# A change to a kernel

A Trainium2 kernel in raw Bass. Each change is traced through the code before it is run; then its result is given, and at the end why.

## The inputs

From the reference program:

~~~python
kernel_name = 'mk_prb_d1_jaxref_r4_421ae0'
_drawn_inputs = setup_inputs
def setup_inputs(seed: int=0):
    np.random.seed(seed)
    _w = jnp.asarray
    def _L0_attn_setup():
        import jax, jax.numpy as jnp
        import numpy as np
        D_MODEL = 256
        N_HEADS = 16
        HEAD_DIM = D_MODEL // N_HEADS
        BUCKET = 64
        key = jax.random.key(seed)
        k1, k2, k3 = jax.random.split(key, 3)
        B, T = (4, 1024)
        x = jax.random.normal(k1, (B, T, D_MODEL), dtype=jnp.float32)
        W_qkv = jax.random.normal(k2, (3 * D_MODEL, D_MODEL), dtype=jnp.float32) * D_MODEL ** (-0.5)
        W_out = jax.random.normal(k3, (D_MODEL, D_MODEL), dtype=jnp.float32) * D_MODEL ** (-0.5)
        return {'x': x, 'W_qkv': W_qkv, 'W_out': W_out}
    _L0_attn_in = _L0_attn_setup()
    def _L0_ffn_setup():
        import jax, jax.numpy as jnp
        import numpy as np
        BLOCK = 16
        _GRID = jnp.array([0.0, 0.5, 1.0, 1.5, 2.0, 3.0, 4.0, 6.0], dtype=jnp.float32)
        _MID = jnp.array([0.25, 0.75, 1.25, 1.75, 2.5, 3.5, 5.0], dtype=jnp.float32)
        def fp4_quant_dequant(x):
            shape = x.shape
            xb = x.reshape(shape[:-1] + (shape[-1] // BLOCK, BLOCK))
            scale = jnp.max(jnp.abs(xb), axis=-1, keepdims=True) / 6.0
            scale = jnp.maximum(scale, jnp.float32(1e-12))
            xn = xb / scale
            idx = jnp.searchsorted(_MID, jnp.abs(xn))
            q = _GRID[idx] * jnp.sign(xn) * scale
            return q.reshape(shape)
        def fp4_linear(x, w):
            xq = fp4_quant_dequant(x)
            wq = fp4_quant_dequant(w)
            return jnp.einsum('bsk,nk->bsn', xq, wq)
        key = jax.random.key(seed)
        k1, k2, k3, k4 = jax.random.split(key, 4)
        H, I = (256, 704)
        x = jax.random.normal(k1, (4, 1024, H), dtype=jnp.float32)
        w_gate = jax.random.normal(k2, (I, H), dtype=jnp.float32) * 0.02
        w_up = jax.random.normal(k3, (I, H), dtype=jnp.float32) * 0.02
        w_down = jax.random.normal(k4, (H, I), dtype=jnp.float32) * 0.02
        return {'x': x, 'w_gate': w_gate, 'w_up': w_up, 'w_down': w_down}
    _L0_ffn_in = _L0_ffn_setup()
    _d = {'L0_attn_x': _L0_attn_in['x'], 'L0_attn_W_qkv': _L0_attn_in['W_qkv'], 'L0_attn_W_out': _L0_attn_in['W_out'], 'L0_ffn_w_gate': _L0_ffn_in['w_gate'], 'L0_ffn_w_up': _L0_ffn_in['w_up'], 'L0_ffn_w_down': _L0_ffn_in['w_down']}
    _x0 = _d['L0_attn_x']
    _d['L0_attn_x'] = jax.random.normal(jax.random.fold_in(jax.random.key(seed), 1), (8, 2048, 256), dtype=_x0.dtype)
    del _x0
    return _d
def setup_inputs(seed=0):
    import zlib
    import numpy as np
    out = dict(_drawn_inputs(seed))
    spreads = {}
    factors = {}
    for name, (base, spread) in spreads.items():
        noise = np.random.default_rng([zlib.crc32(name.encode()), seed]).standard_normal(out[name].shape)
        drawn = base * np.exp(spread * noise) if base else spread * noise
        out[name] = jnp.asarray(drawn.astype(out[name].dtype))
    for name, factor in factors.items():
        out[name] = (out[name] * factor).astype(out[name].dtype)
    return out
~~~

## The kernel

This version passes the check below. Parts that the changes do not touch are left out, as marked.

~~~python
import concourse.bass as bass
from concourse import mybir
from contextlib import ExitStack
def linear_attention_fp4_ffn_block(nc, x, wqkv_t, wout_t, wgate, wup, wdown, out):
    fp32, fp16, bf16, i32, u16 = mybir.dt.float32, mybir.dt.float16, mybir.dt.bfloat16, mybir.dt.int32, mybir.dt.uint16
    ALU = mybir.AluOpType
    ACT = mybir.ActivationFunctionType
    AX = mybir.AxisListType
    ABSMAX = bass.bass_isa.ReduceOp.absmax
    P = 128
    NTOK, D = x.shape
    NT = NTOK // P
    NP = NT // 2
    HEADS, HD = 16, 16
    BUCKET = 64
    SEQ = 2048
    SEQ_TILES = SEQ // BUCKET
    KC = D // P
    HG = 2
    HH = HEADS // (2 * HG)
    VW = HH * HD
    CW = VW + HH
    SW = CW + HH
    F = wgate.shape[0]
    FH = F // 2
    BL = 16
    XB, FB = D // BL, F // BL
    HT = 2 * F // P
    FC = F // P
    FR = F - FC * P
    WR = 8
    WP = F // WR
    XS = 2.0 ** 11
    EPS = 1e-5
    SIX = 1.0 / 6.0
    TINY = 1e-12
    MSQ = float((0.185 * 2.0 ** 22) ** 0.5)
    MROUND = 563.0 * 8192.0 + 4096.0
    SIX_TIE = SIX * (1.0 + 2.5 * 2.0 ** -23)
    TIE = 1.0 - 2.0 ** -22
# ... lines 41 to 47 stand in the diff
        def sb(name, shape, dt=fp32):
            return ctx.enter_context(nc.sbuf_tensor(name, shape, dt))
        def pb(name):
            return ctx.enter_context(nc.psum_tensor(name, [P, 512], fp32))
        def sem(name):
            return ctx.enter_context(nc.semaphore(name))
        raw_qkv = sb("raw_qkv", [P, KC, 3 * D])
        raw_out = sb("raw_out", [P, KC, D])
        raw_gate = sb("raw_gate", [WP, WR, D])
        raw_up = sb("raw_up", [WP, WR, D])
        raw_down = sb("raw_down", [P, KC, F])
        w_qkv = sb("w_qkv", [P, 2, KC, 3 * D], fp16)
        w_out = sb("w_out", [P, 2, KC, D], fp16)
        w_gate = sb("w_gate", [P, 2, KC, F], fp16)
        w_up = sb("w_up", [P, 2, KC, F], fp16)
        w_down_cat = sb("w_down_cat", [P, HT, D], fp16)
# ... lines 64 to 69 left out
        q_cols = sb("q_cols", [P, KC, 3 * F], fp16)
# ... lines 71 to 82 left out
        ident16 = sb("ident16", [P, P], fp16)
# ... lines 84 to 89 left out
        xring = sb("xring", [P, XCH, 2, D])
# ... lines 91 to 118 left out
        xq_s = sb("xq_s", [P, 2, 2, D], fp16)
        xqt = sb("xqt", [P, 2, 2, D], fp16)
# ... lines 121 to 132 left out
        hq_s = q_flat[:, 0:4 * F].rearrange("p (t k) -> p t k", t=2)
        hqt = q_flat[:, 4 * F:4 * F + 2 * HT * P].rearrange("p (t m k) -> p t m k", t=2, k=P)
# ... lines 135 to 142 left out
        tr16 = trp[:, 0:2 * P].bitcast(fp16)
# ... lines 144 to 168 left out
        q_max = sem("q_max")
        q_shift = sem("q_shift")
        q_exp = sem("q_exp")
        kv_done = sem("kv_done")
        qt_tr = sem("qt_tr")
        qt_done = sem("qt_done")
        ctx_done = sem("ctx_done")
        snap_done = sem("snap_done")
        num_done = sem("num_done")
        att_step = sem("att_step")
        att_tr = sem("att_tr")
        att_split = sem("att_split")
# ... lines 181 to 194 stand in the diff
        o_step = sem("o_step")
        x_dram = x.rearrange("(q s n t p) d -> q n s p t d", s=2, t=2, p=BUCKET, n=SEQ_TILES // 2)
        out_dram = out.rearrange("(q s n t p) d -> q n s p t d", s=2, t=2, p=BUCKET, n=SEQ_TILES // 2)
        def after(t, per=1, nth=None):
            nth = per if nth is None else nth
            if isinstance(t, int):
                return 0 if t < 0 else NT * per if t >= NT else t * per + nth
            return t * per + nth
        def begun(t):
            return not isinstance(t, int) or t >= 0
        def is_tile(t):
            return not isinstance(t, int) or 0 <= t < NT
        def pairs_of(ap):
            return ap.rearrange("p (o b i) -> p o b i", o=1, i=1).broadcast_to([P, BL // 2, ap.shape[1], 2])
        def twice(ap):
            return ap.rearrange("p (b i) -> p b i", i=1).broadcast_to([P, ap.shape[1], 2])
        def over_pairs(ap):
            return ap.rearrange("p (o c) -> p o c", o=1).broadcast_to([P, BL // 2, ap.shape[1]])
        block = ctx.enter_context(nc.Block())
        @block.sync
        def _(sp):
            step_rows = WP // (BL // 2)
            for done, dst, src in ((w_in[0], raw_gate, wgate), (w_in[1], raw_up, wup)):
                rows = src.rearrange("(o i p b) k -> o p b i k", i=2, p=step_rows, b=WR // 2)
                for o in range(BL // 2):
                    sp.dma_start(dst[o * step_rows:(o + 1) * step_rows, :, :].rearrange("p (b i) k -> p b i k", i=2),
                                 rows[o]).then_inc(done, 16)
            for done, dst, src in ((w_in[2], raw_down, wdown.rearrange("(c p) k -> p c k", p=P)),
                                   (w_in[3], raw_qkv, wqkv_t.rearrange("(c p) n -> p c n", p=P)),
                                   (w_in[4], raw_out, wout_t.rearrange("(c p) n -> p c n", p=P))):
                sp.dma_start(dst[:, :, :], src).then_inc(done, 16)
            SP_N = SEQ_TILES // 2
            halves = [slice(s * BUCKET, (s + 1) * BUCKET) for s in range(2)]
            def load(q, n):
                i = q * SP_N + n
                if not isinstance(i, int) or i >= 1:
# ... lines 231 to 236 stand in the diff
                i = q * SP_N + n
# ... lines 238 to 261 stand in the diff
            nc.gpsimd.memset(ident32[:, :], 0.0).then_inc(pool_zero, 1)
            nc.gpsimd.memset(mask[:, :, :], 1.0).then_inc(pool_zero, 1)
            nc.gpsimd.memset(neg_half[:, :], -0.5).then_inc(pool_zero, 1)
            nc.gpsimd.memset(zeros16[:, :], 0.0).then_inc(pool_zero, 1)
            nc.gpsimd.memset(vaug[:, :, :, :, :, :], 0.0).then_inc(pool_zero, 1)
            nc.gpsimd.memset(var_mul[:, :], 1.0 / D * XS ** -2).then_inc(pool_zero, 1)
            nc.gpsimd.memset(var_add[:, :], EPS * XS ** -2).then_inc(pool_zero, 1)
            pool.wait_ge(pool_zero, 7)
            nc.gpsimd.affine_select(out=ident32[:, :], in_=ident32[:, :], compare_op=ALU.not_equal, fill=1.0,
                                    base=0, pattern=[[-1, P]], channel_multiplier=1).then_inc(pool_zero, 1)
            for i, (cols, pat) in enumerate(((mask[:, :, 0:VW].rearrange("p f (h e) -> p f h e", e=HD), [[-VW, 2], [-HD, HH], [0, HD]]),
                                             (mask[:, :, VW:CW], [[-VW, 2], [-HD, HH]]))):
                nc.gpsimd.affine_select(out=cols, in_=cols, compare_op=ALU.is_ge, fill=0.0, base=0,
                                        pattern=pat, channel_multiplier=1).then_inc(pool_zero, 1)
                pool.wait_ge(pool_zero, 9 + 2 * i)
                nc.gpsimd.affine_select(out=cols, in_=cols, compare_op=ALU.is_ge, fill=0.0, base=HD - 1,
                                        pattern=[[-step, n] for step, n in pat], channel_multiplier=-1).then_inc(pool_zero, 1)
            pool.wait_ge(pool_zero, 12)
            nc.gpsimd.tensor_copy(ident16[:, :], ident32[:, :]).then_inc(consts, 1)
# ... lines 281 to 284 left out
            nc.gpsimd.tensor_tensor(minus16[:, :], zeros16[:, 0:P], ident16[:, :], ALU.subtract).then_inc(minus_ready, 1)
# ... lines 286 to 290 left out
            def rstd_of(t, par):
# ... lines 292 to 294 left out
                if begun(t - 2):
# ... lines 296 to 308 left out
            def step(n, d):
                k, par, odd = 2 * n + d, d, 1 - d
# ... lines 311 to 313 left out
            for n, (w, dst) in enumerate(((raw_qkv, w_qkv), (raw_out, w_out))):
# ... lines 315 to 328 left out
            with pool.Fori(2, NP - 2) as n:
                for d in range(2):
                    step(n, d)
            for n in range(NP - 2, NP + 2):
# ... lines 333 to 335 left out
        def _(act):
# ... lines 337 to 339 left out
            def high_rows(m):
                act.wait_ge(mat_step[m], 9)
                nc.scalar.activation(q_rows[0:WP, m, 0, :].rearrange("p (x b i) -> p x b i", i=2, b=XB),
                                     mat_mid[m][:, :].rearrange("p (x i b) -> p x b i", i=2, b=XB), ACT.Copy).then_inc(mat_hi[m], 1)
            def copy_rows(m):
                for part in range(2):
                    for c in range(KC):
# ... lines 347 to 349 left out
                        nc.scalar.activation((w_gate, w_up)[m][:, part, c, :].rearrange("k (p r) -> k r p", r=WR),
                                             src.rearrange("k (r p) -> k r p", r=WR), ACT.Copy).then_inc(prep_ev, 1)
            def mean_waits(n, d):
# ... lines 353 to 356 left out
                if begun(t - 1):
                    act.wait_ge(squares_done, after(t - 1))
                if begun(t - 2):
                    act.wait_ge(rstd_step, after(t - 2, 4))
            def mean_of(n, d):
# ... lines 362 to 364 left out
                nc.scalar.activation(scratch[:, :], xring[:, (n + d // 2) % XCH, d % 2, :], ACT.Copy, scale=-1.0 / D,
# ... lines 366 to 370 left out
            def squares_of(n, d):
# ... lines 372 to 374 left out
                nc.scalar.activation(scratch[:, :], xring[:, (n + d // 2) % XCH, d % 2, :], ACT.Square,
                                     bias=neg_mean[:, d % 2, :], accum_out=squares[:, d % 2, :])\
                    .then_inc(squares_done, 1)
            def normalise_waits(t):
# ... lines 379 to 381 left out
                if begun(t - 2):
                    act.wait_ge(xnt_tr, after(t - 2))
                if begun(t - 2):
                    act.wait_ge(xq_step, after(t - 2, 8, 6))
            def normalise(n, d):
                if not is_tile(2 * n + d):
                    return
                nc.scalar.activation(xn[:, d % 2, :], xring[:, (n + d // 2) % XCH, d % 2, :], ACT.Identity,
                                     bias=shift[:, d % 2, :], scale=rstd[:, d % 2, :]).then_inc(xn_done, 1)
            def split_xnt(t, par, part):
                if not is_tile(t):
                    return
                act.wait_ge((xnt_tr, xnt_less)[part], after(t))
                if part == 0 and begun(t - 2):
                    act.wait_ge(qkv_done, after(t - 2))
                nc.scalar.activation(xnt[:, par, part, :], tr32, ACT.Copy).then_inc(xnt_split, 1)
            def exp_k(t, par):
# ... lines 399 to 404 left out
                for s in range(2):
                    rows = slice(s * BUCKET, (s + 1) * BUCKET)
                    nc.scalar.activation(vaug[rows, par, :, :, s, 0:VW].rearrange("p g f e -> p (g f) e"),
                                         kv[rows, D:2 * D].rearrange("p (o e) -> p o e", e=VW), ACT.Copy,
                                         scale=2.0 ** -19).then_inc(kv_done, 1)
            def exp_q(t, par):
# ... lines 411 to 413 left out
                if begun(t - 2):
                    act.wait_ge(qt_tr, after(t - 2))
                nc.scalar.activation(qexp[:, par, :], qsh[:, par, :], ACT.Exp, scale=c_q[:, :]).then_inc(q_exp, 1)
            def copy_qt(t, par):
                if not is_tile(t):
                    return
                act.wait_ge(qt_tr, after(t))
                if begun(t - 2):
                    act.wait_ge(num_done, after(t - 2))
                nc.scalar.activation(qt[:, par, :], tr32, ACT.Copy).then_inc(qt_done, 1)
            def split_att(t, par, part):
                if not is_tile(t):
                    return
                act.wait_ge((att_tr, att_less)[part], after(t))
# ... lines 428 to 441 stand in the diff
                act.wait_ge(gu_done, after(t, 2, half + 1))
                if begun(t - 1):
# ... lines 444 to 478 stand in the diff
            step(-2, 0)
            step(-2, 1)
            for n, (w, dst) in enumerate(((raw_qkv, w_qkv), (raw_out, w_out))):
                act.wait_ge(factors, 8)
                nc.scalar.activation(dst[:, 0, :, :], w[:, :, :], ACT.Copy, scale=wscale[:, n:n + 1]).then_inc(proj_hi, 1)
                nc.scalar.activation(w[:, :, :], w[:, :, :], ACT.Copy, scale=wscale[:, n:n + 1]).then_inc(proj_hi, 1)
            step(-1, 0)
            high_rows(0)
            magic_w(2)
            copy_rows(0)
            high_rows(1)
# ... lines 490 to 492 left out
            for i, (dst, parts) in enumerate(((w_down_cat[:, 0:4, :], P), (w_down_cat[:, 4:8, :], P),
# ... lines 494 to 497 left out
                nc.scalar.activation(dst, src.rearrange("k (m n) -> k m n", n=D), ACT.Copy).then_inc(prep_ev, 1)
# ... lines 499 to 501 left out
            with act.Fori(2, NP - 2) as n:
                for d in range(2):
                    step(n, d)
            for n in range(NP - 2, NP + 2):
# ... lines 506 to 508 left out
        def _(dve):
# ... lines 510 to 559 left out
            def shift_q(t, par):
# ... lines 561 to 563 left out
                if begun(t - 2):
# ... lines 565 to 569 left out
            def snapshot(t):
# ... lines 571 to 573 left out
                if begun(t - 1):
# ... lines 575 to 579 left out
            def attention(t, par, part):
# ... lines 581 to 583 left out
                if part == 0:
                    dve.wait_ge(num_done, after(t))
                    if begun(t - 1):
# ... lines 587 to 595 left out
                if part == 3:
                    dve.wait_ge(att_step, after(t, 4, 3))
                    if begun(t - 2):
# ... lines 599 to 603 left out
            def gate_h(t, half, par):
# ... lines 605 to 607 left out
                if begun(t - 1):
# ... lines 609 to 612 left out
            def times_up(t, half, par):
# ... lines 614 to 616 left out
                if begun(t - 2):
                    dve.wait_ge(hq_step, after(t - 2, 14, 8))
                nc.vector.tensor_tensor(h[:, par, half * FH:(half + 1) * FH], ga[:, half, :],
                                        unit[(par + half) % 2][1][:, 0:FH], ALU.mult).then_inc(h_done, 1)
            def block_max_h(t, par):
# ... lines 622 to 624 left out
                nc.vector.tensor_reduce(hblk[:, 0, :], h[:, par, :].rearrange("p (o b i) -> p b o i", b=FB, i=2), AX.XY, ALU.max,
                                        apply_absolute_value=True).then_inc(hq_step, 1)
            def block_max_x(t, par):
# ... lines 628 to 630 left out
                nc.vector.tensor_reduce(xblk[:, 0, :], xn[:, par, :].rearrange("p (b j) -> p b j", j=BL), AX.X, ALU.max,
                                        apply_absolute_value=True).then_inc(xq_step, 1)
            def block_scales(t, par, u, upar):
                do_h, do_x = is_tile(t), is_tile(u)
                if do_x:
                    dve.wait_ge(xq_step, after(u, 8, 1))
                    nc.vector.tensor_scalar(xblk[:, 1, :], xblk[:, 0, :], SIX_TIE * 2.0 ** 11, XS * TINY * 2.0 ** 11, ALU.mult, ALU.max)\
                        .then_inc(xq_step, 1)
                if do_h:
                    dve.wait_ge(hq_step, after(t, 14, 1))
                    nc.vector.tensor_scalar(hblk[:, 1, :], hblk[:, 0, :], SIX_TIE, h_floor[:, :], ALU.mult, ALU.max)\
                        .then_inc(hq_step, 1)
                if do_x:
                    dve.wait_ge(xq_step, after(u, 8, 2))
                    nc.vector.reciprocal(xblk[:, 2, :], xblk[:, 1, :]).then_inc(xq_step, 1)
                if do_h:
                    dve.wait_ge(hq_step, after(t, 14, 2))
                    nc.vector.tensor_reduce(hrow[:, 0, :], hblk[:, 1, :], AX.X, ALU.max).then_inc(hq_step, 1)
                if do_h:
                    nc.vector.reciprocal(hblk[:, 2, :], hblk[:, 1, :]).then_inc(hq_step, 1)
                    dve.wait_ge(hq_step, after(t, 14, 3))
                    nc.vector.tensor_scalar(hrow[:, 1, :], hrow[:, 0, :], 2.0 ** -23, None, ALU.mult)\
                        .then_inc(hq_step, 1)
                if do_x:
                    nc.vector.tensor_copy(xs_hi[:, :].rearrange("p (b i) -> p b i", i=2), twice(xblk[:, 1, :])).then_inc(xq_step, 1)
                if do_h:
                    dve.wait_ge(hq_step, after(t, 14, 5))
                    nc.vector.reciprocal(hrow[:, 2, :], hrow[:, 1, :]).then_inc(hq_step, 1)
                if do_x:
                    dve.wait_ge(xq_step, after(u, 8, 4))
                    nc.vector.tensor_tensor(xs_lo[:, :].rearrange("p (b i) -> p b i", i=2), twice(xblk[:, 1, :]),
                                            xs_hi[:, :].rearrange("p (b i) -> p b i", i=2), ALU.subtract).then_inc(xq_step, 1)
                if do_h:
                    dve.wait_ge(hq_step, after(t, 14, 6))
                    nc.vector.tensor_scalar(hs_hi[:, :].rearrange("p (b i) -> p b i", i=2), twice(hblk[:, 1, :]), hrow[:, 2, :], None, ALU.mult)\
                        .then_inc(hq_step, 1)
            def over_scales_h(t, par):
                if not is_tile(t):
                    return
                dve.wait_ge(hq_step, after(t, 14, 4))
                if begun(t - 1):
                    dve.wait_ge(hq_step, after(t - 1, 14, 9))
                rows = lambda ap: ap.rearrange("p (o b i) -> p o b i", b=FB, i=2)
                nc.vector.tensor_tensor(rows(hv[:, :]), rows(h[:, par, :]), pairs_of(hblk[:, 2, :]), ALU.mult)\
                    .then_inc(hq_step, 1)
            def over_scales_x(t, par):
                if not is_tile(t):
                    return
                dve.wait_ge(xq_step, after(t, 8, 3))
                if begun(t - 1):
                    dve.wait_ge(xq_round, after(t - 1, 3, 1))
                nc.vector.tensor_tensor(xv[:, :].rearrange("p (o b i) -> p o b i", b=XB, i=2),
                                        xn[:, par, :].rearrange("p (b o i) -> p o b i", b=XB, i=2),
                                        pairs_of(xblk[:, 2, :]), ALU.mult).then_inc(xq_step, 1)
            def round_h(t, part):
                if not is_tile(t):
                    return
                if part == 0:
                    dve.wait_ge(hq_step, after(t, 14, 8))
                    nc.vector.tensor_scalar(hw[:, :], hv[:, :].bitcast(u16)[:, 1:2 * F:2], 1, None, ALU.bitwise_or)\
                        .then_inc(hq_step, 1)
                if part == 1:
                    dve.wait_ge(hq_step, after(t, 14, 9))
                    nc.vector.tensor_scalar(hu[:, :], hw[:, :].bitcast(bf16), 2.0 ** -14, None, ALU.mult)\
                        .then_inc(hq_step, 1)
                if part == 2:
                    dve.wait_ge(hq_step, after(t, 14, 10))
                    if begun(t - 1):
                        dve.wait_ge(hq_step, after(t - 1, 14))
                    nc.vector.tensor_scalar(hq[:, :], hu[:, :].bitcast(u16), GRID16, -GRID16, ALU.add, ALU.add)\
                        .then_inc(hq_step, 1)
            def round_x(t, part):
                if not is_tile(t):
                    return
                if part == 0:
                    dve.wait_ge(xq_step, after(t, 8, 6))
# ... lines 707 to 709 left out
                    dve.wait_ge(xq_round, after(t, 3, 1))
                    nc.vector.tensor_scalar(xu[:, :], xw[:, :].bitcast(bf16), 2.0 ** -3, None, ALU.mult)\
                        .then_inc(xq_round, 1)
                if part == 2:
                    dve.wait_ge(xq_round, after(t, 3, 2))
                    if begun(t - 1):
                        dve.wait_ge(xq_step, after(t - 1, 8))
                    nc.vector.tensor_scalar(xq[:, :], xu[:, :].bitcast(u16), GRID16, -GRID16, ALU.add, ALU.add)\
                        .then_inc(xq_round, 1)
            def scale_h(t, par, part):
                if not is_tile(t):
                    return
# ... lines 722 to 728 stand in the diff
                if not is_tile(t):
                    return
                rows = lambda ap: ap.rearrange("p (o c) -> p o c", c=2 * XB)
# ... lines 732 to 738 stand in the diff
                    .then_inc(xq_step, 1)
            def row_factor(t, par):
                if not is_tile(t):
                    return
                dve.wait_ge(hq_step, after(t, 14, 7))
                nc.vector.scalar_tensor_tensor(hs_lo[:, :].rearrange("p (b i) -> p b i", i=2), twice(hblk[:, 1, :]), hrow[:, 2, :],
                                               hs_hi[:, :].rearrange("p (b i) -> p b i", i=2), ALU.mult,
                                               ALU.subtract).then_inc(hq_step, 1)
                if begun(t - 2):
                    dve.wait_ge(o_step, after(t - 2, 2))
                nc.vector.tensor_scalar(c_row[:, par, :], hrow[:, 1, :], c_d[:, :], None, ALU.mult)\
                    .then_inc(c_row_done, 1)
            def add_up(n, d, part):
                t = 2 * n + d
                if not is_tile(t):
                    return
                here = xring[:, (n + d // 2) % XCH, d % 2, :]
                if part == 0:
                    dve.wait_ge(proj_done, after(t))
                    if begun(t - 2):
                        dve.wait_ge(o_step, after(t - 2, 2))
                    nc.vector.scalar_tensor_tensor(osum[:, d % 2, :], attp, c_o[:, :], here, ALU.mult, ALU.add)\
                        .then_inc(o_step, 1)
                else:
                    dve.wait_ge(o_step, after(t, 2, 1))
                    dve.wait_ge(c_row_done, after(t))
                    nc.vector.scalar_tensor_tensor(here, downp, c_row[:, d % 2, :], osum[:, d % 2, :], ALU.mult,
                                                   ALU.add).then_inc(o_step, 1)
            def step(n, d):
                k, par, odd = 2 * n + d, d, 1 - d
                block_max_x(k + 2, par)
                scale_x(k + 1, odd)
                block_max_h(k - 1, odd)
                block_scales(k - 1, odd, k + 2, par)
                max_q(k + 1, odd)
                over_scales_h(k - 1, odd)
                shift_q(k + 1, odd)
                add_up(n, d - 3, 0)
                round_h(k - 1, 0)
                over_scales_x(k + 2, par)
                round_h(k - 1, 1)
                add_up(n, d - 3, 1)
                round_h(k - 1, 2)
                gate_h(k, 0, par)
                row_factor(k - 1, odd)
                round_x(k + 2, 0)
                times_up(k, 0, par)
                round_x(k + 2, 1)
                attention(k, par, 0)
                scale_h(k - 1, odd, 0)
                scale_h(k - 1, odd, 1)
# ... lines 790 to 847 left out
            down = [mat_mid[2][:, c * F:(c + 1) * F].rearrange("p (o i b) -> p o b i", i=2, b=FB) for c in range(KC)]
            cols = lambda c, i: q_cols[:, c, i * F:(i + 1) * F].rearrange("p (o b i) -> p o b i", i=2, b=FB)
            for i in range(2):
                for c in range(KC):
                    nc.vector.tensor_copy(cols(c, i), down[c]).then_inc(mat_hi[2], 1)
            dve.wait_ge(mat_hi[2], KC)
            for c in range(KC):
# ... lines 855 to 859 left out
            with dve.Fori(2, NP - 2) as n:
                for d in range(2):
                    step(n, d)
            for n in range(NP - 2, NP + 2):
# ... lines 864 to 866 left out
        def _(pe):
            pe.wait_ge(consts, 7)
            pe.wait_ge(minus_ready, 1)
            def clear_context():
                nc.tensor.matmul(ctxp[:, 0:2 * HG * CW], zeros16[:, 0:P], zeros16[:, :], start=True, stop=True,
                                 skip_group_check=True).then_inc(ctx_done, 1)
            def three_passes(outs, stat_hi, stat_lo, hi, lo, first, last):
                for o, m in zip(outs, hi):
                    nc.tensor.matmul(o, stat_hi, m, start=first, stop=False)
                for o, m in zip(outs, lo):
                    nc.tensor.matmul(o, stat_hi, m, start=False, stop=False)
                for o, m in zip(outs, hi):
                    end = nc.tensor.matmul(o, stat_lo, m, start=False, stop=last)
                return end
            def transpose_xn(t, par):
# ... lines 882 to 893 stand in the diff
                last.then_inc(xnt_tr, 1)
            def less_xn(t, par):
                if not is_tile(t):
                    return
                pe.wait_ge(xnt_split, after(t, 2, 1))
                nc.tensor.matmul(tr32, minus16[:, :], xnt[:, par, 0, :], start=False, stop=True, skip_group_check=True)\
                    .then_inc(xnt_less, 1)
            def project_qkv(t, par):
                if not is_tile(t):
                    return
                pe.wait_ge(xnt_split, after(t, 2))
                if begun(t - 2):
                    pe.wait_ge(h_done, after(t - 2, 2, 1))
                outs = (unit[par][0][:, :], unit[par][1][:, 0:D])
                for c in range(KC):
                    hi, lo = ((w_qkv[:, s, c, D:3 * D], w_qkv[:, s, c, 0:D]) for s in range(2))
                    last = three_passes(outs, xnt[:, par, 0, c * P:(c + 1) * P], xnt[:, par, 1, c * P:(c + 1) * P],
                                        hi, lo, c == 0, c == KC - 1)
                last.then_inc(qkv_done, 1)
            def transpose_q(t, par):
                if not is_tile(t):
# ... lines 915 to 922 stand in the diff
                last.then_inc(qt_tr, 1)
            def bucket(t, par, clears):
                if not is_tile(t):
                    return
                pe.wait_ge(snap_done, after(t))
                pe.wait_ge(qt_done, after(t))
                if begun(t - 1):
                    pe.wait_ge(att_step, after(t - 1, 4))
                for g in range(HG):
                    for s in range(2):
                        rows = slice(s * BUCKET, (s + 1) * BUCKET)
                        last = nc.tensor.matmul(nump[rows, g * 2 * SW:(g + 1) * 2 * SW],
                                                qt[:, par, g * P + s * BUCKET:g * P + (s + 1) * BUCKET],
                                                snap[:, g, s, :, :].rearrange("p f c -> p (f c)"), start=True, stop=True)
                last.then_inc(num_done, 1)
                if clears:
                    clear_context()
                    return
                pe.wait_ge(kv_done, after(t, 3))
                for g in range(HG):
                    for f in range(2):
                        last = nc.tensor.matmul(ctxp[f * VW:(f + 1) * VW, g * 2 * CW:(g + 1) * 2 * CW],
                                                kexp[:, par, g * P + f * VW:g * P + (f + 1) * VW],
                                                vaug[:, par, g, f, :, :].rearrange("p s c -> p (s c)"),
                                                start=False, stop=False, skip_group_check=True)
                last.then_inc(ctx_done, 1)
            def transpose_att(t, par):
# ... lines 950 to 958 stand in the diff
                last.then_inc(att_tr, 1)
            def less_att(t, par):
                if not is_tile(t):
                    return
# ... lines 963 to 982 stand in the diff
                elif 0 in chunks:
                    pe.wait_ge(q_shift, after(t + 1))
                    pe.wait_ge(kv_done, after(t + 1, 3))
                cols = slice(half * FH, (half + 1) * FH)
                for c in chunks:
                    hi, lo = ((w_gate[:, s, c, cols], w_up[:, s, c, cols]) for s in range(2))
                    last = three_passes((gate[:, 0:FH], up[:, 0:FH]), xqt[:, par, 0, c * P:(c + 1) * P],
# ... lines 990 to 1011 stand in the diff
                pe.wait_ge(att_split, after(t, 2))
                if begun(t - 1):
                    pe.wait_ge(o_step, after(t - 1, 2))
                for c in range(KC):
                    three_passes((attp,), att_t[:, par, 0, c * P:(c + 1) * P], att_t[:, par, 1, c * P:(c + 1) * P],
                                 (w_out[:, 0, c, :],), (w_out[:, 1, c, :],), c == 0, c == KC - 1)
# ... lines 1018 to 1024 stand in the diff
                        nc.tensor.matmul(downp, hqt[:, par, m, :], w_down_lo[:, m, :], start=False, stop=False)
                nc.tensor.matmul(downp, hqt[0:FR, par, FC, :], w_down_lo[0:FR, FC, :], start=False, stop=True)\
# ... lines 1027 to 1048 stand in the diff
            step(-2, 1)
            step(-1, 0)
            for n in range(2):
                if n == 1:
                    pe.wait_ge(proj_lo, 1)
                    step(-1, 1)
                for part in range(2):
                    pe.wait_ge((mat_hi, mat_lo)[part][n], 1)
                    for c in range(KC):
                        i = n * 4 + part * 2 + c
                        if i > 3:
                            pe.wait_ge(prep_ev, i - 3)
                        bank = prep_banks[i % 4][:, :].bitcast(fp16)
                        for r in range(WR):
                            last = nc.tensor.transpose(bank[:, r * WP:(r + 1) * WP],
                                                       q_rows[0:WP, n, part, r * D + c * P:r * D + (c + 1) * P],
                                                       ident16[0:WP, 0:WP])
                        last.then_inc(prep_tr, 1)
            pe.wait_ge(mat_hi[2], 2 * KC)
            lo0 = 2 * F
            for i, starts in enumerate(([m * P for m in range(0, 4)], [m * P for m in range(4, 8)],
                                        [m * P for m in range(8, 11)], [lo0 + m * P for m in range(0, 4)],
                                        [lo0 + 4 * P], [lo0 + 5 * P])):
                if i == 3:
                    pe.wait_ge(mat_lo[2], KC)
# ... lines 1074 to 1076 left out
                for m, at in enumerate(starts):
                    for c in range(KC):
                        last = nc.tensor.transpose(bank[0:width, m * D + c * P:m * D + (c + 1) * P],
                                                   q_cols[:, c, at:at + width], ident16[:, :])
                last.then_inc(prep_tr, 1)
            pe.wait_ge(proj_lo, 2)
            pe.wait_ge(prep_ev, 14)
            seq_pairs = SEQ_TILES // 2
# ... lines 1085 to 1087 left out
            with pe.Fori(2, seq_pairs - 1) as n:
                for d in range(2):
                    step(n, d)
            with pe.Fori(1, NT // SEQ_TILES) as s:
                for d in range(2):
                    step(s * seq_pairs - 1, d, ends=(d == 1))
                with pe.Fori(0, seq_pairs - 1) as m:
                    for d in range(2):
                        step(s * seq_pairs + m, d)
            for n in range(NP - 1, NP + 1):
                for d in range(2):
                    step(n, d)
def kernel(L0_attn_x, L0_attn_W_qkv, L0_attn_W_out, L0_ffn_w_gate, L0_ffn_w_up, L0_ffn_w_down):
# ... lines 1101 to 1103 left out
    B, T, D = L0_attn_x.shape
# ... lines 1105 to 1125 left out
~~~

## The check

Each version is built for the chip and then run in the instruction-level simulator with its race detector on. The run must end, and the outputs must be finite and agree with the reference within bounds. A version can fail by a data race, a semaphore race, a deadlock, NaN or inf, wrong values, a read of memory that it has not written, or a refusal by the build. The simulator fills memory that was never written with NaN and refuses most reads of bytes that still belong to an earlier tile.

## Change 1, to the kernel above

~~~diff
--- before.py
+++ after.py
@@ -41,7 +41,8 @@
     UNTIE = 1.0 - 2.5 * 2.0 ** -23
     GRID16 = 1.5 * 2.0 ** 32
     XCH = 8
-    STORE_LAG = 4
+    STORE_LAG = 3
+    LOAD_LEAD = 4
     MATRICES = (("gate", WP, WR * D), ("up", WP, WR * D), ("down", P, KC * F))
     ctx = ExitStack()
     with ctx:
@@ -181,14 +182,13 @@
         att_less = sem("att_less")
         xq_step = sem("xq_step")
         xq_round = sem("xq_round")
-        xq_tr = sem("xq_tr")
         xqt_done = sem("xqt_done")
         gu_done = sem("gu_done")
         tanh_done = sem("tanh_done")
         ga_done = sem("ga_done")
         h_done = sem("h_done")
         hq_step = sem("hq_step")
-        hq_tr = sem("hq_tr")
+        sp_turn = sem("sp_turn")
         hqt_done = sem("hqt_done")
         c_row_done = sem("c_row_done")
         proj_done = sem("proj_done")
@@ -231,6 +231,7 @@
                     sp.wait_ge(x_in, i * 32)
                 if not isinstance(i, int) or i >= XCH:
                     sp.wait_ge(x_out, (i - XCH + 1) * 32)
+                sp.sem_inc(sp_turn, 1)
                 for s in range(2):
                     sp.dma_start(xring[halves[s], n % XCH, :, :], x_dram[q, n, s]).then_inc(x_in, 16)
             def store(q, n):
@@ -238,24 +239,60 @@
                 if not isinstance(i, int) or i >= 1:
                     sp.wait_ge(x_out, i * 32)
                 sp.wait_ge(o_step, (i + 1) * 4)
+                sp.sem_inc(sp_turn, 1)
                 for s in range(2):
                     sp.dma_start(out_dram[q, n, s], xring[halves[s], n % XCH, :, :]).then_inc(x_out, 16)
-            for n in range(XCH):
+            def turn_xq(t, par):
+                if not is_tile(t):
+                    return
+                sp.wait_ge(xq_step, after(t, 8))
+                if begun(t - 2):
+                    sp.wait_ge(gu_done, after(t - 2, 2))
+                sp.sem_inc(sp_turn, 1)
+                sp.dma_start_transpose(xqt[:, par, :, :].rearrange("p s (c k) -> p (s c) k", k=P),
+                                       xq_s[:, par, :, :].rearrange("p s k -> p (s k)")).then_inc(xqt_done, 16)
+            def turn_h(t, par):
+                if not is_tile(t):
+                    return
+                sp.wait_ge(hq_step, after(t, 14))
+                if begun(t - 2):
+                    sp.wait_ge(proj_done, after(t - 2))
+                sp.sem_inc(sp_turn, 1)
+                sp.dma_start_transpose(hqt[:, par, :, :], hq_s[:, par, :]).then_inc(hqt_done, 16)
+            def turn(i):
+                for d in range(2):
+                    turn_xq(2 * i + d + 1, 1 - d)
+                    turn_h(2 * i + d - 1, 1 - d)
+            def pair(q, n, loads=True, stores=True):
+                turn(q * SP_N + n)
+                if loads:
+                    load(*((q, n + LOAD_LEAD) if not isinstance(n, int) or n + LOAD_LEAD < SP_N else (q + 1, n + LOAD_LEAD - SP_N)))
+                if stores:
+                    store(*((q, n - STORE_LAG) if not isinstance(n, int) or n >= STORE_LAG else (q - 1, n - STORE_LAG + SP_N)))
+            last = NT // SEQ_TILES - 1
+            for n in range(LOAD_LEAD):
                 load(0, n)
-                if n >= STORE_LAG:
-                    store(0, n - STORE_LAG)
-            with sp.Fori(XCH, SP_N) as n:
-                load(0, n)
-                store(0, n - STORE_LAG)
-            with sp.Fori(1, NT // SEQ_TILES) as q:
+            turn(-1)
+            for n in range(STORE_LAG):
+                pair(0, n, stores=False)
+            for n in range(STORE_LAG, 2 * LOAD_LEAD):
+                pair(0, n)
+            with sp.Fori(2 * LOAD_LEAD, SP_N - LOAD_LEAD) as n:
+                pair(0, n)
+            with sp.Fori(1, last) as q:
+                for n in range(SP_N - LOAD_LEAD, SP_N):
+                    pair(q - 1, n)
                 for n in range(STORE_LAG):
-                    load(q, n)
-                    store(q - 1, SP_N - STORE_LAG + n)
-                with sp.Fori(STORE_LAG, SP_N) as n:
-                    load(q, n)
-                    store(q, n - STORE_LAG)
+                    pair(q, n)
+                with sp.Fori(STORE_LAG, SP_N - LOAD_LEAD) as n:
+                    pair(q, n)
+            for n in range(SP_N - LOAD_LEAD, SP_N):
+                pair(last - 1, n)
+            for n in range(SP_N):
+                pair(last, n, loads=(n < SP_N - LOAD_LEAD))
+            turn(NP)
             for n in range(SP_N - STORE_LAG, SP_N):
-                store(NT // SEQ_TILES - 1, n)
+                store(last, n)
             sp.wait_ge(x_out, NP * 32)
         @block.gpsimd
         def _(pool):
@@ -428,14 +465,6 @@
                 if part == 0 and begun(t - 2):
                     act.wait_ge(proj_done, after(t - 2))
                 nc.scalar.activation(att_t[:, par, part, :], tr32, ACT.Copy).then_inc(att_split, 1)
-            def copy_xqt(t, par):
-                if not is_tile(t):
-                    return
-                act.wait_ge(xq_tr, after(t))
-                if begun(t - 2):
-                    act.wait_ge(gu_done, after(t - 2, 2))
-                nc.scalar.activation(xqt[:, par, :, :], tr16.rearrange("p (s k) -> p s k", s=2), ACT.Copy)\
-                    .then_inc(xqt_done, 1)
             def tanh_gate(t, half, par):
                 if not is_tile(t):
                     return
@@ -444,35 +473,22 @@
                     act.wait_ge(ga_done, after(t - 1, 2, half + 1))
                 nc.scalar.activation(th[:, half, :], unit[(par + half) % 2][0][:, 0:FH], ACT.Tanh, scale=c_g[:, :])\
                     .then_inc(tanh_done, 1)
-            def copy_hqt(t, par, fill):
-                if not is_tile(t):
-                    return
-                m0, m1 = 4 * fill, min(4 * fill + 4, HT)
-                act.wait_ge(hq_tr, after(t, 3, fill + 1))
-                if begun(t - 2):
-                    act.wait_ge(proj_done, after(t - 2))
-                nc.scalar.activation(hqt[:, par, m0:m1, :], tr16[:, 0:(m1 - m0) * P]
-                                     .rearrange("p (m k) -> p m k", k=P), ACT.Copy).then_inc(hqt_done, 1)
             def step(n, d):
                 k, par, odd = 2 * n + d, d, 1 - d
-                copy_hqt(k - 2, par, 0)
                 split_att(k - 1, odd, 0)
                 exp_k(k + 1, odd)
                 split_att(k - 1, odd, 1)
-                copy_hqt(k - 2, par, 1)
-                copy_hqt(k - 2, par, 2)
                 exp_q(k + 1, odd)
                 tanh_gate(k, 0, par)
                 split_xnt(k + 2, par, 0)
                 normalise_waits(k + 3)
                 mean_waits(n, d + 4)
+                split_xnt(k + 2, par, 1)
                 tanh_gate(k, 1, par)
-                split_xnt(k + 2, par, 1)
-                copy_qt(k + 1, odd)
                 normalise(n, d + 3)
                 mean_of(n, d + 4)
                 squares_wait(k + 4)
-                copy_xqt(k + 1, odd)
+                copy_qt(k + 1, odd)
                 squares_of(n, d + 4)
             magic_w(0)
             magic_w(1)
@@ -722,7 +738,7 @@
                 rows = lambda ap: ap.rearrange("p (o c) -> p o c", c=2 * FB)
                 dve.wait_ge(hq_step, after(t, 14, 12))
                 if begun(t - 2):
-                    dve.wait_ge(hq_tr, after(t - 2, 3))
+                    dve.wait_ge(hqt_done, after(t - 2) * 16)
                 nc.vector.tensor_tensor(rows(hq_s[:, par, part * F:(part + 1) * F]), rows(hq[:, :].bitcast(fp16)),
                                         over_pairs((hs_hi, hs_lo)[part][:, :]), ALU.mult).then_inc(hq_step, 1)
             def scale_x(t, par):
@@ -732,7 +748,7 @@
                 dve.wait_ge(xq_round, after(t, 3))
                 dve.wait_ge(xq_step, after(t, 8, 5))
                 if begun(t - 2):
-                    dve.wait_ge(xq_tr, after(t - 2))
+                    dve.wait_ge(xqt_done, after(t - 2) * 16)
                 nc.vector.tensor_tensor(rows(xq_s[:, par, 0, :]), rows(xq[:, :].bitcast(fp16)), over_pairs(xs_hi[:, :]), ALU.mult)\
                     .then_inc(xq_step, 1)
                 nc.vector.tensor_tensor(rows(xq_s[:, par, 1, :]), rows(xq[:, :].bitcast(fp16)), over_pairs(xs_lo[:, :]), ALU.mult)\
@@ -882,12 +898,12 @@
                 if not is_tile(t):
                     return
                 pe.wait_ge(xn_done, after(t))
-                if begun(t - 4):
-                    pe.wait_ge(hqt_done, after(t - 4, 3))
+                if begun(t - 3):
+                    pe.wait_ge(att_split, after(t - 3, 2))
+                elif begun(t - 2):
+                    pe.wait_ge(qt_done, after(t - 2))
                 elif t > 0:
                     pe.wait_ge(xnt_split, after(t - 1, 2))
-                    pe.wait_ge(xqt_done, after(t - 2))
-                    pe.wait_ge(att_split, after(t - 3, 2))
                 for c in range(KC):
                     last = nc.tensor.matmul(tr32[:, c * P:(c + 1) * P], xn[:, par, c * P:(c + 1) * P], ident32[:, :],
                                             start=(c == 0), stop=False, is_transpose=True, skip_group_check=True)
@@ -915,8 +931,8 @@
                     return
                 pe.wait_ge(q_exp, after(t))
                 pe.wait_ge(xnt_split, after(t + 1, 2))
-                if begun(t - 3):
-                    pe.wait_ge(hqt_done, after(t - 3, 3))
+                if begun(t - 2):
+                    pe.wait_ge(att_split, after(t - 2, 2))
                 for c in range(KC):
                     last = nc.tensor.transpose(tr32[:, c * P:(c + 1) * P], qexp[:, par, c * P:(c + 1) * P],
                                                ident32[:, :])
@@ -950,9 +966,7 @@
                 if not is_tile(t):
                     return
                 pe.wait_ge(att_step, after(t, 4))
-                if begun(t - 1):
-                    pe.wait_ge(hqt_done, after(t - 1, 3, 1))
-                pe.wait_ge(xqt_done, after(t + 1))
+                pe.wait_ge(qt_done, after(t + 1))
                 for c in range(KC):
                     last = nc.tensor.matmul(tr32[:, c * P:(c + 1) * P], att[:, par, c * P:(c + 1) * P], ident32[:, :],
                                             start=(c == 0), stop=False, is_transpose=True, skip_group_check=True)
@@ -963,20 +977,11 @@
                 pe.wait_ge(att_split, after(t, 2, 1))
                 nc.tensor.matmul(tr32, minus16[:, :], att_t[:, par, 0, :], start=False, stop=True, skip_group_check=True)\
                     .then_inc(att_less, 1)
-            def transpose_xq(t, par):
-                if not is_tile(t):
-                    return
-                pe.wait_ge(xq_step, after(t, 8))
-                pe.wait_ge(qt_done, after(t))
-                for i in range(2 * KC):
-                    last = nc.tensor.transpose(tr16[:, i * P:(i + 1) * P],
-                                               xq_s[:, par, i // KC, (i % KC) * P:(i % KC + 1) * P], ident16[:, :])
-                last.then_inc(xq_tr, 1)
             def gate_up(t, half, par, chunks=range(KC)):
                 if not is_tile(t):
                     return
                 gate, up = unit[(par + half) % 2]
-                pe.wait_ge(xqt_done, after(t))
+                pe.wait_ge(xqt_done, after(t) * 16)
                 if half == 0:
                     if begun(t - 1) and 0 in chunks:
                         pe.wait_ge(h_done, after(t - 1, 2))
@@ -990,22 +995,6 @@
                                         xqt[:, par, 1, c * P:(c + 1) * P], hi, lo, c == 0, c == KC - 1)
                 if KC - 1 in chunks:
                     last.then_inc(gu_done, 1)
-            def transpose_h(t, par, fill):
-                if not is_tile(t):
-                    return
-                pe.wait_ge(hq_step, after(t, 14))
-                if fill == 0:
-                    pe.wait_ge(xqt_done, after(t + 2))
-                    if begun(t - 1):
-                        pe.wait_ge(hqt_done, after(t - 1, 3))
-                else:
-                    pe.wait_ge(hqt_done, after(t, 3, fill))
-                if fill == 1:
-                    pe.wait_ge(att_split, after(t + 1, 2))
-                for i, m in enumerate(range(4 * fill, min(4 * fill + 4, HT))):
-                    last = nc.tensor.transpose(tr16[:, i * P:(i + 1) * P], hq_s[:, par, m * P:(m + 1) * P],
-                                               ident16[:, :])
-                last.then_inc(hq_tr, 1)
             def project_att(t, par):
                 if not is_tile(t):
                     return
@@ -1018,7 +1007,7 @@
             def project_h(t, par):
                 if not is_tile(t):
                     return
-                pe.wait_ge(hqt_done, after(t, 3))
+                pe.wait_ge(hqt_done, after(t) * 16)
                 for m in range(HT):
                     nc.tensor.matmul(downp, hqt[:, par, m, :], w_down_cat[:, m, :], start=(m == 0), stop=False)
                     if m < FC:
@@ -1027,22 +1016,17 @@
                     .then_inc(proj_done, 1)
             def step(n, d, ends=False):
                 k, par, odd = 2 * n + d, d, 1 - d
-                transpose_h(k - 2, par, 0)
                 project_qkv(k + 1, odd)
                 transpose_att(k - 1, odd)
                 bucket(k, par, ends)
                 less_att(k - 1, odd)
-                gate_up(k, 0, par, (0,))
-                transpose_h(k - 2, par, 1)
-                gate_up(k, 0, par, (1,))
-                transpose_h(k - 2, par, 2)
+                gate_up(k, 0, par)
+                transpose_xn(k + 2, par)
                 gate_up(k, 1, par, (0,))
-                transpose_xn(k + 2, par)
+                less_xn(k + 2, par)
                 gate_up(k, 1, par, (1,))
-                less_xn(k + 2, par)
                 transpose_q(k + 1, odd)
                 project_att(k - 2, par)
-                transpose_xq(k + 1, odd)
                 project_h(k - 2, par)
             clear_context()
             step(-2, 0)
~~~

### Trace

1. Hunks in order.
 - Constants: `STORE_LAG` 4→3, new `LOAD_LEAD = 4`. These steer the `xring` slots (`XCH = 8`).
 - Semaphores: `xq_tr` and `hq_tr` go, `sp_turn` comes.
 - `load`/`store`: `sp.sem_inc(sp_turn, 1)` before the DMAs.
 - SP body: `turn_xq` and `turn_h` do DMA transposes `xq_s`→`xqt` and `hq_s`→`hqt`, adding 16 to `xqt_done`/`hqt_done`. New `turn`, `pair` and loops.
 - ACT: `copy_xqt` and `copy_hqt` removed; `copy_qt` moves after `squares_wait`; `split_xnt(k+2,1)` moves before `tanh_gate(k,1)`.
 - DVE: `scale_h` and `scale_x` wait `after(t - 2) * 16`.
 - PE: new waits in `transpose_xn`, `transpose_q`, `transpose_att` on the bank of `tr32`; `transpose_xq`/`transpose_h` removed; `gate_up` and `project_h` wait multiples of 16; step reordered.

2. Loop coverage. NT = 128, NP = 64, SP_N = 16, last = 3. Prologue `load` 0..3. Pairs (0,0..2) without stores, (0,3..7), Fori (0,8..11). Fori q = 1, 2 gives (q-1,12..15), (q,0..2), (q,3..11). Then (2,12..15) and (3,0..15), with loads for n < 12. Loads reach pair 4..63: (0,0) loads 4, (0,12) loads (1,0), (3,11) loads (3,15). Stores: (0,3) stores 0, (1,0) stores (0,13), (3,15) stores (3,12), and the tail stores 13..15. Each pair is loaded and stored once. `turn(NP)` yields only `turn_h(127, 1)`, since tiles 129, 130 and 128 fail `is_tile`.

3. Ring slots. `load` of pair j waits `x_out >= (j - 7) * 32`, so store j-8 has landed. At pair i the load is i+4, needing store i-4, issued at pair i-1. `store(i-3)` comes next and waits `o_step >= (i-2)*4`, tiles through 2i-5. The preceding `turn_h(2i)` needs DVE step 2i+1, whose `add_up` is already at tile 2i-2. Both waits can be met.

4. Could SP's in-order queue starve a load? At step k ACT reads tile k+4. `load(i+4)` follows `turn_h(2i)`, which needs DVE step 2i+1 and so at most about tile 2i+5, in pair i+2. That pair was issued two pairs earlier. At startup `turn_xq(0)` needs step -1 (tile 3), with pairs 0..3 loaded. No cycle there.

5. PE against ACT at step k. `transpose_att(k-1)` needs `qt_done(k)`, from the end of ACT step k-1. `transpose_xn(k+2)` needs `att_split(k-1)`, early in ACT step k. `split_xnt(k+2,1)` needs `less_xn`, placed before the `gate_up(k,1)` that feeds the later `tanh_gate(k,1)`. `copy_qt(k+1)` needs `transpose_q`, which needs `q_exp(k+1)` and both splits, all earlier on ACT. No cycle shows.

6. The `tr32` bank. Tenants now run att(k-1), xn(k+2), q(k+1). Each waits for the previous tenant's ACT read: `qt_done(k)`, `att_split(k-1,2)`, `xnt_split(k+2,2)`. First trips: xn(1) waits `xnt_split(0)`; q(0) waits `xnt_split(1)`; xn(2) waits `qt_done(0)` through the new `elif`; xn(3) waits `att_split(0,2)`. No read is left uncovered.

7. Operands. `hq_s[:, par, :]` is 1408 = 11×128 fp16 columns and `hqt[:, par]` is [128, 11, 128]; `xq_s` flattens to 512 = 4×128 and `xqt` to four blocks. The Trainium skill's DMA page asks for HWDGE, an SBUF destination, 2-byte data and partitions in multiples of 16: SP, SBUF, fp16, 128. All transposes come from SP, one stream, so the two-stream corruption rule does not apply.

8. Data reuse. `turn_xq(t)` overwrites `xqt[par]` after `gu_done(t-2, 2)`, and reads `xq_s` after eight `xq_step`s. `turn_h(t)` overwrites `hqt[par]` after `proj_done(t-2)`. `hqt` lies over `q_flat`, whose relation to `q_cols`/`q_rows` is in left-out lines; the first `turn_h(0)` in any case follows `gate_h(0)` and hence PE step 0, after the preparation transposes. Those lines hold, provided a wait on `xqt_done` or `hqt_done` means the named tile landed.

9. Does `xqt_done >= 16*(t+1)` mean tile t landed? It formerly advanced by 1 from in-order ACT. Now each DMA raises it by 16 from several engines. The Trainium skill's DMA page says completion is not FIFO per issuing engine, and that two DMAs in flight on one semaphore can satisfy a wait before the earlier has landed. The question becomes whether DMA t-1 must have landed when DMA t issues.

10. `turn_xq(t)` waits `xq_step(t, 8)` and `gu_done(t-2, 2)`. The second proves only tile t-2. `xq_step(t,8)` is `scale_x(t)` in DVE step t-1, right after `block_max_x(t+1)`; its new wait is `xqt_done >= 16*(t-1)`, tile t-2 again. `block_max_x(t+1)` leans on `normalise(t+1)` in ACT step t-2, whose printed waits are `xnt_tr(t-1)` and `xq_step(t-1,6)`. The reader of `xqt(t-1)` is `gate_up(t-1)` in PE step t-1, which the printed chain does not reach.

11. Between the two issues SP passes `turn_h(t-3)`, needing `hq_step(t-3,14)`: DVE step t-2, after `gate_h(t-2)`, so again tile t-2. A load or store may stand there and waits `x_in`, `x_out` or `o_step` of older tiles. `sp_turn` is only incremented in printed code; it waits for nothing. Numbers: t = 5. When DMA 5 issues, the value is proved ≥ 64 (tiles 0..3), while DMA 4 may still be adding 65..80. `gate_up(4)` waits 80, which increments of DMA 5 can help meet.

12. The same for h. `turn_h(t)` proves `proj_done(t-2)`. `scale_h(t)` follows `gate_h(t+1,0)`, hence PE's `gate_up(t+1,0)`, which precedes `project_h(t-1)` in PE step t+1. Tile t-1's `hqt` DMA is unproved when tile t's issues, and `project_h(t-1)` waits `hqt_done >= 16*t`. By contrast `load` and `store` first wait `x_in >= i * 32` and `x_out >= i * 32`, closing this for their semaphores; the new transposes have no such line.

13. Weighing. Ring, bank, order and shapes close. What stays open is two overlapping DMAs on each of `xqt_done` and `hqt_done`, with waits that different increments can meet. The `xqt_done` case comes first, at DMA 1 behind DMA 0, before wrong data would show. In practice the DMAs are about a step apart, so values would probably stay right, and a detector that takes one queue as ordered would let it through. The forecast is a semaphore race.

Verdict before the run: it fails with a semaphore race (chance of passing: 37 in 100).

### Result

The version failed with a data race.

~~~text
RaceCondition: Single-core race (core 0)
READ(xq_s) without proper synchronization with prior op WRITE(xq_s) which is DVE instruction #52, but this READ is only synchronized with DVE instructions through #51. The current op is SDMA packets on HWDGE queue of SP (qSPDynamicHW) engines 0,1,2,3,4,5,6,7,8,9,10,11,12,13,14,15 (#27 on engine 0).
Prior Instruction I-2458 : DVE TensorTensor out=[dt.float16@xq_s_set+256:[[1024, 128], [1, 256]]] in=[dt.float16@xq_set:[[256, 128], [1, 256]], dt.float16@xs_lo_set:[[32, 128], [0, 8], [1, 32]]] op=AluOpType.mult  update:S[xq_step]++1
Current Instruction I-88 :  SP DmaTransposeAnt out=[dt.float16@xqt_set:[[1024, 128], [128, 4], [1, 128]]] in=[dt.float16@xq_s_set:[[1024, 128], [1, 512]]] tile_src_rows=16 tile_src_cols=128  update:S[xqt_done]+=16
~~~

## Trying a fix

The message names DVE #52, the `xs_lo` write into the second half of `xq_s`; the SP transpose is covered only through #51. `block_max_x(k + 2)` runs before `scale_x(k + 1)`. Tile 0 supplies six increments, `block_max_x(1)` the seventh and the two `scale_x(0)` writes the eighth and ninth. `turn_xq(0)` waits 8. The removed `transpose_xq` was also covered by the `qt_done` chain through `q_shift`; the change left that out. The wait must reach 8t+9, or 1024 at tile 127: `after(t + 1, 8, 1)` gives both. `hq_step` needs no such shift, since `block_max_h` follows the previous tile's `scale_h`. Counts met by another tile's increments also threaten `xqt_done` and `hqt_done` (steps 9 to 12), so each transpose waits for its predecessor.

~~~diff
--- before.py
+++ after.py
@@ -246,5 +246,7 @@
                 if not is_tile(t):
                     return
-                sp.wait_ge(xq_step, after(t, 8))
+                sp.wait_ge(xq_step, after(t + 1, 8, 1))
+                if begun(t - 1):
+                    sp.wait_ge(xqt_done, after(t - 1) * 16)
                 if begun(t - 2):
                     sp.wait_ge(gu_done, after(t - 2, 2))
@@ -256,4 +258,6 @@
                     return
                 sp.wait_ge(hq_step, after(t, 14))
+                if begun(t - 1):
+                    sp.wait_ge(hqt_done, after(t - 1) * 16)
                 if begun(t - 2):
                     sp.wait_ge(proj_done, after(t - 2))
~~~

The ninth increment belongs to the `xs_lo` write, so the transpose now follows both halves of `xq_s`. `block_max_x(t + 1)` already precedes that write, so the larger count adds no cycle. The waits on `xqt_done` and `hqt_done` name transposes that SP issued earlier, and order the next increments behind the counted ones. Left-out lines or the reordered `tr32` use may still hide a fault, but the printed waits look closed. Chance of passing: 77 in 100.

The patched version passed the check.

The run confirms that the patched waits satisfy the check; the patched version was not run on a chip. The patch cures the fault. The waits on `xqt_done` and `hqt_done` were not tested alone, so their need is not proven by a run. They give up overlap between consecutive transposes of one kind. "the `qt_done` chain through `q_shift`" is likely only: the wait in `exp_q` is left out.

## Why change 1 failed

The deciding rule is the code's own count: a wait on a total that one engine's compute instructions raise proves only the increments up to that total, in issue order, whichever tile they belong to. Before the change the same early count was likely covered by `qt_done(t)`, as `shift_q(t)` comes after `scale_x(t)` in `step`. From tile 1 on, PE's queue had a printed wait as well: `gate_up(t - 1, 1)` waits for `q_shift` of tile t and came before `transpose_xq(t)`; the increment of `q_shift` is in left-out lines. The transpose on SP has neither wait in front of it. A chip could read stale low parts too, since no printed line orders the second write before the DMA; timing might hide it.

The trace in hindsight. Step 8 went wrong: "reads `xq_s` after eight `xq_step`s" assumed that the eight belong to tile t. Step 10 even says that `scale_x(t)` comes "right after `block_max_x(t+1)`", and both increment `xq_step`. Its "`xq_step(t,8)` is `scale_x(t)`" makes the same slip: the count 8t+8 is only the first of the two writes, save at tile 127. In step 11, "of older tiles" is wrong for `x_in`: that wait covers loads issued earlier, which hold later tiles too; it still does not prove that the transpose of tile t-1 landed. No step listed `pe.wait_ge(qt_done, after(t))` among the waits that went with `transpose_xq`.

Steps 9 to 12 hold about the shared semaphores: nothing printed proves that DMA t-1 landed before DMA t issues. Nothing is ordered across DMA engines, and the message shows the transpose on sixteen of them, so an increment of DMA t on one engine can come before one of DMA t-1 on another. The first run stopped at the other race, so whether the checker would report this one was not shown. The patched version closes it by waiting for the earlier transpose before each issue. Step 13 ranked it first because the race on `xq_s` was missed.

To carry over. When a reader moves to another engine and keeps a wait on a cumulative semaphore, list the producer's increments in issue order across neighbouring tiles and check that the awaited number reaches the last write needed. List, too, each other wait that the removed reader had, those earlier in its engine's queue included.
